# A change to a kernel

A Trainium2 kernel in raw Bass. Each change is traced through the code before it is run; then its result is given, and at the end why.

## The inputs

The reference program's inputs, by name, type and shape:

~~~text
L0_attn_a_x: float32 [8, 1024, 128]
L0_attn_a_Wqkv: float32 [384, 128]
L0_attn_a_bqkv: float32 [384]
L0_attn_a_gq: float32 [128]
L0_attn_a_gk: float32 [128]
L0_attn_a_Wout: float32 [128, 128]
L0_attn_a_bout: float32 [128]
L0_attn_a_gout: float32 [128]
L0_attn_b_time_decay: float32 [128]
L0_attn_b_time_first: float32 [128]
L0_attn_b_time_mix_k: float32 [1, 1, 128]
L0_attn_b_time_mix_v: float32 [1, 1, 128]
L0_attn_b_time_mix_r: float32 [1, 1, 128]
L0_attn_b_Wk: float32 [128, 128]
L0_attn_b_Wv: float32 [128, 128]
L0_attn_b_Wr: float32 [128, 128]
L0_attn_b_Wo: float32 [128, 128]
L0_ffn_Wr: float32 [8, 128]
L0_ffn_br: float32 [8]
L0_ffn_Wl1: float32 [8, 128, 512]
L0_ffn_bl1: float32 [8, 512]
L0_ffn_Wl2: float32 [8, 256, 128]
L0_ffn_bl2: float32 [8, 128]
L0_ffn_biases_N: float32 [8]
~~~

## The kernel

This version passes the check below. Parts that the changes do not touch are left out, as marked.

~~~python
from contextlib import ExitStack
import concourse.bass as bass
from concourse import mybir
F32 = mybir.dt.float32
F32R = mybir.dt.float32r
BF16 = mybir.dt.bfloat16
I32 = mybir.dt.int32
U32 = mybir.dt.uint32
ALU = mybir.AluOpType
ACT = mybir.ActivationFunctionType
AX = mybir.AxisListType
P = 128
BATCH, SEQ, D = 8, 1024, 128
TOKENS = BATCH * SEQ
TPC = 4
CHUNK = TPC * P
HALVES = SEQ // CHUNK
# ... lines 18 to 25 left out
XROWS = XPARTS * P
REGION = TOKENS + XROWS
# ... lines 28 to 41 left out
K_ID, K_TRI, K_BLOCK = 0, P, 2 * P
# ... lines 43 to 49 left out
V_DECAY, V_FIRST, V_MIXK, V_MIXV, V_MIXR = range(5)
def program(nc, x, cosine, sine, consts, w_qkv, w_out, g_qk, g_qk_swapped, g_out, bias_cols, w_router,
            router_rows, w_up, w_down, up_bias, down_bias, channel, w_k, w_v, w_r, w_o, out):
    with ExitStack() as ctx:
        def sb(name, shape, dt=F32):
            return ctx.enter_context(nc.sbuf_tensor(name, shape, dt))
        def sem(name):
            return ctx.enter_context(nc.semaphore(name))
        def sem2(name):
            return [sem(f"{name}{c}") for c in range(HALVES)]
# ... lines 60 to 62 left out
        x3_dram = dram("x3_dram", [TOKENS, D])
# ... lines 64 to 75 left out
        gqks_sb = sb("gqks_sb", [P, 2 * D])
        gout_sb = sb("gout_sb", [P, D])
# ... lines 78 to 83 stand in the diff
        ones_bf = sb("ones_bf", [P, P], BF16)
        tri_bf = sb("tri_bf", [P, P], BF16)
        ones8 = sb("ones8", [P, NE])
        ln_eps = sb("ln_eps", [P, 1])
        rms_eps = sb("rms_eps", [P, 1])
        ch_sb = sb("ch_sb", [P, 5])
        w_sb = sb("w_sb", [P, 1])
        exp_decay = sb("exp_decay", [P, 1])
# ... lines 92 to 95 left out
        wo_sb = sb("wo_sb", [P, D])
        tail_rows = sb("tail_rows", [P, ROW_W])
        ident = k_sb[:, K_ID:K_ID + P]
# ... lines 99 to 106 stand in the diff
        stats = halves("stats", [P, TPC, 6])
        moment = halves("moment", [P, TPC, 2])
        dev = halves("dev", [P, TPC])
        rstd = halves("rstd", [P, TPC])
        shift = halves("shift", [P, TPC])
        shift2 = halves("shift2_", [P, TPC])
        stats2 = halves("stats2_", [P, TPC, 6])
        moment2 = halves("moment2_", [P, TPC, 2])
        dev2 = halves("dev2_", [P, TPC])
        rstd2 = halves("rstd2_", [P, TPC])
        hffn_t = halves("hffn_t", [P, CHUNK])
# ... lines 118 to 121 left out
        rope2 = sb("rope2", [P, TPC, 2 * D])
# ... lines 123 to 176 left out
        result_row = [sb(f"result_row{i}", [P, XPARTS], I32) for i in range(SLOTS)]
        ytile = [sb(f"ytile{i}", [P, XPARTS, D]) for i in range(SLOTS)]
# ... lines 179 to 191 stand in the diff
        qf_t, attn_t = halves("qf_t", [P, CHUNK]), halves("attn_t", [P, CHUNK])
        pair2 = lambda name, shape, dt: [sb(f"{name}{i}", shape, dt) for i in range(2)]
# ... lines 194 to 196 left out
        expo = sb("expo", [P, 4, SEQ])
# ... lines 198 to 204 left out
        tiles4 = lambda a: a.rearrange("p (j n) -> p j n", j=TPC)
        ps_half = [bank[0], bank[1]]
# ... lines 207 to 217 left out
        ps_r = pair(0)
        ps_turn3 = bank[3]
        ps_k, ps_v = pair(4), pair(6)
# ... lines 221 to 224 left out
        x_loaded, xold_loaded, x_stored = sem2("x_loaded"), sem2("xold_loaded"), sem2("x_stored")
        var_ready, dev_ready, h_ready, h_turned, ht_ready = (
            sem2("var_ready"), sem2("dev_ready"), sem2("h_ready"), sem2("h_turned"), sem2("ht_ready"))
# ... lines 228 to 232 left out
        out_ready, outdev_ready, xres_ready = sem2("out_ready"), sem2("outdev_ready"), sem2("xres_ready")
        scale_ready, scale2_ready = sem2("scale_ready"), sem2("scale2_ready")
        var2_ready, dev2_ready, h2_ready, h2_turned, h2t_ready = (
            sem2("var2_ready"), sem2("dev2_ready"), sem2("h2_ready"), sem2("h2_turned"), sem2("h2t_ready"))
        score_ready, member_ready, rank_ready = sem("score_ready"), sem("member_ready"), sem("rank_ready")
        place_ready = sem("place_ready")
        queued = [sem2(f"queued{s}_") for s in range(2)]
        seen_ready, count_ready, tail_ready, tails_queued = (
            sem("seen_ready"), sem("count_ready"), sem("tail_ready"), sem("tails_queued"))
        table_ready, gate_in, gate_exp = sem("table_ready"), sem("gate_in"), sem("gate_exp")
        xtile_in = [sem(f"xtile_in{i}") for i in range(SLOTS)]
        xt_ready, bias_ready = sem("xt_ready"), sem("bias_ready")
        tile_up_in = [sem(f"tile_up_in{i}") for i in range(WSLOTS)]
        xtile_turned, up_ready, silu_ready, gated_ready = (
            sem("xtile_turned"), sem("up_ready"), sem("silu_ready"), sem("gated_ready"))
        y_ready, ytile_ready = sem("y_ready"), sem("ytile_ready")
        y_stored = [sem(f"y_stored{i}") for i in range(SLOTS)]
        results_in, place_taken = sem2("results_in"), sem("place_taken")
# ... lines 251 to 260 stand in the diff
        final_weighted, final_first, final_ready = sem("final_weighted"), sem("final_first"), sem("final_ready")
        block = ctx.enter_context(nc.Block())
        def rows(dram_ap, chunk):
            return dram_ap[bass.ds(chunk * CHUNK, CHUNK), :].rearrange("(j p) d -> p j d", p=P)
        FIRST, SECOND = 0, 1
        PLACE_STEPS = 3
        SCATTERS = 16 * TPC * TOPK
        def queued_by(batches):
            return batches * SCATTERS + 16
# ... lines 270 to 288 left out
        def _(sp):
# ... lines 290 to 303 left out
            def store(c, m, dst, row):
                sp.wait_ge(xres_ready[c], m)
                sp.dma_start(rows(dst, row * HALVES + c), xres[c][:]).then_inc(x_stored[c], 16)
            def tails(f):
                sp.wait_ge(tail_ready, f + 1)
                for e in range(NE):
                    row = sp.value_load(tail_i[0:1, e:e + 1], min_val=0, max_val=NE * REGION - XROWS)
                    sp.dma_start(queue_dram[bass.ds(row, XROWS), :].rearrange("(h p) w -> p h w", p=P),
                                 tail_rows[:, None, :].to_broadcast([P, XPARTS, ROW_W])).then_inc(tails_queued, 16)
            def experts(f):
                tails(f)
                for c in range(HALVES):
                    sp.wait_ge(queued[0][c], queued_by(BATCH // 2 + f * BATCH))
                    sp.wait_ge(queued[1][c], queued_by(BATCH // 2))
                sp.wait_ge(tails_queued, 16 * NE * (f + 1))
                sp.wait_ge(table_ready, f + 1)
                def load(t, i):
                    row = sp.value_load(tile_row[0:1, bass.ds(t, 1)], min_val=0, max_val=NE * REGION - XROWS)
                    sp.dma_start(xtile[i][:], queue_dram[bass.ds(row, XROWS), :].rearrange("(h p) w -> p h w", p=P)).then_inc(xtile_in[i], 16)
                for t in range(SLOTS):
                    load(t, t)
                def reload(n, i):
                    sp.wait_ge(gated_ready, done(f, n * STEP + i) + GATED_FIRST)
# ... lines 327 to 344 left out
            with sp.Fori(1, BATCH - 1) as m:
                for c in range(HALVES):
                    sp.wait_ge(h_ready[c], m + 1)
                    sp.dma_start(xin[c][:], rows(x, m * HALVES + (HALVES + c))).then_inc(x_loaded[c], 16)
                next_residual(m)
            next_residual(BATCH - 1)
            for c in range(HALVES):
                store(c, BATCH, x1_dram, BATCH - 1)
                sp.wait_ge(x_stored[c], 16 * (BATCH + 1))
                sp.dma_start(xin[c][:], rows(x1_dram, c)).then_inc(x_loaded[c], 16)
            experts(FIRST)
            def load_sums(m):
                for c in range(HALVES):
# ... lines 358 to 372 stand in the diff
            experts(SECOND)
            def load_final(i, chunk):
                load_results(chunk, final_y[i], final_in[i])
            def store_final(i, chunk):
                sp.dma_start(rows(out, chunk), final_out[i][:]).then_inc(out_stored[i], 16)
            for i in range(RING):
                load_final(i, i)
            with sp.Fori(1, CHUNKS // RING) as n:
                for i in range(RING):
                    sp.wait_ge(final_ready, n * RING + (i + 1 - RING))
# ... lines 383 to 390 left out
        def _(pool):
# ... lines 392 to 406 left out
            def scatter(m, s, paced):
                pool.wait_ge(place_ready, m)
                pool.sem_inc(place_taken, 1)
                for c in range(HALVES):
                    for j in range(TPC):
                        if paced and c + j:
                            pace(m, c * TPC + j)
                            pool.sem_inc(place_taken, 1)
                        for k in range(TOPK):
                            at = (c * TPC + j) * TOPK + k
                            nc.gpsimd.indirect_dma_start(
                                queue_dram, bass.IndirectOffsetOnAxis(ap=place_i[s][:, at:at + 1], axis=0),
                                hffn[s][c][:, j, :], None).then_inc(queued[s][c], 16)
# ... lines 420 to 435 left out
            for c in range(HALVES):
                for s in range(2):
                    pool.dma_start(queue_dram[bass.ds((2 * s + c + 1) * REGION - 1, 1), :], tail_rows[0:1, :]).then_inc(queued[s][c], 16)
            for i in range(SLOTS):
                pool.dma_start(result_dram[bass.ds(NO_RESULT + P + i, 1), :], tail_rows[0:1, 0:D]).then_inc(y_stored[i], 16)
            with pool.Fori(0, 2) as n:
                scatter(n * 2 + 1, 1, True)
                scatter(n * 2 + 2, 0, True)
            scatter(5, 1, True)
            scatter(6, 0, False)
# ... lines 446 to 472 stand in the diff
            step = [0]
            def begin():
                act.sem_clear(act_step)
                step[0] = 0
            def settle(ins):
                step[0] += 1
                ins.then_inc(act_step, 1)
                act.wait_ge(act_step, step[0])
# ... lines 481 to 486 stand in the diff
                    last = nc.scalar.activation(dst[c][:, j, 0:D], src[c][:, j, :], ACT.Identity, bias=shift[c][:, j:j + 1], scale=rstd[c][:, j:j + 1])
                last.then_inc(normed[c], 1)
            def copy_turned(c, m, done, src, dst, ready):
                act.wait_ge(done[c], m)
                nc.scalar.activation(dst, src, ACT.Copy).then_inc(ready[c], 1)
            def empty_qkv(m, tiles):
                for tile in tiles:
                    c, j = divmod(tile, TPC)
                    act.wait_ge(qkv_done, m * BT + (tile + 1 - BT))
                    nc.scalar.activation(qkv[c][:, j, 0:3 * D], ps_qkv[j % 2][:, 0:3 * D], ACT.Copy).then_inc(qkv_taken, 1)
# ... lines 497 to 511 left out
            def scale_relu(c, m):
                act.wait_ge(rotated_ready[c], m)
                act.wait_ge(qkrstd_ready[c], m)
                for half, dst, ready in ((1, kf[c], kf_ready[c]), (0, qf[c], qf_ready[c])):
                    for j in range(TPC):
                        last = nc.scalar.activation(dst[:, j, :], rotated[c][:, j, half * D:(half + 1) * D], ACT.Relu,
                                                    scale=qk_rstd[c][:, half, j:j + 1])
# ... lines 519 to 598 left out
            def weight(m):
                nc.scalar.activation(gate[:].rearrange("p (j k) -> p j k", k=TOPK),
                                     gate_all[:, bass.ds(m * BT - BT, BT), :], ACT.Copy).then_inc(gate_taken, 1)
                act.wait_ge(gate_taken, m)
                for c in range(HALVES):
                    act.wait_ge(results_in[c], m * 16)
                    weigh(back_x[c], gate[:, c * TPC * TOPK:(c + 1) * TPC * TOPK], weighted[c])
                act.wait_ge(weighted[HALVES - 1], m)
            def weight_final(n):
                nc.scalar.activation(gate4[:].rearrange("p (j k) -> p j k", k=TOPK),
                                     gate_all[:, bass.ds(n * (RING * TPC) - RING * TPC, RING * TPC), :], ACT.Copy).then_inc(gate_taken, 1)
                act.wait_ge(gate_taken, n + BATCH)
                for i in range(RING):
# ... lines 612 to 662 stand in the diff
                attention(m, m + 1, m + 2)
            attention(BATCH - 1, BATCH, None)
            attention(BATCH, None, None)
            plan(FIRST)
# ... lines 667 to 680 stand in the diff
            with act.Fori(1, CHUNKS // RING + 1) as n:
                weight_final(n)
        @block.tensor
        def _(pe):
# ... lines 685 to 688 left out
            def bias(dst, column, width, stop):
# ... lines 690 to 723 left out
            def turn_for_router(c, m, s):
                pe.wait_ge(h2_ready[c], m)
                turn(ps_half[c], hffn[s][c]).then_inc(h2_turned[c], 1)
            def scores(m):
                for c in range(HALVES):
                    pe.wait_ge(h2t_ready[c], m)
                    for j in range(TPC):
                        last = nc.tensor.matmul(ps_score[:, c * TPC + j, :], hffn_t[c][:, j * P:(j + 1) * P], wrouter_sb[:],
                                                start=True, stop=True)
                last.then_inc(score_ready, 1)
            def ranks(m):
                pe.wait_ge(member_ready, m)
                nc.tensor.matmul(ps_rank, tri_bf[:], member[:], start=True, stop=False)
                for j in range(BT - 1):
                    nc.tensor.matmul(ps_rank[:, j + 1:, :], ones_bf[:],
                                     member[:, j:j + 1, :].to_broadcast([P, BT - 1 - j, NE]), start=False, stop=False)
                nc.tensor.matmul(ps_rank, ones_bf[:], seen[:, None, :].to_broadcast([P, BT, NE]),
                                 start=False, stop=True).then_inc(rank_ready, 1)
# ... lines 742 to 820 left out
            def turn_in(m):
                for c in range(HALVES):
                    pe.wait_ge(h_ready[c], m)
                    if c:
                        pe.wait_ge(ht_ready[0], m)
                    turn(ps_turn3, hmix[c]).then_inc(h_turned[c], 1)
            def project(dst, i, halves=range(HALVES)):
                for c in halves:
                    part = dst[:, c * CHUNK:(c + 1) * CHUNK]
# ... lines 830 to 864 stand in the diff
                turn(ps_turn[c], hmix[c]).then_inc(h_turned[c], 1)
            pe.wait_ge(setup_done, 1)
# ... lines 867 to 870 left out
            with pe.Fori(0, BATCH // 2 - 1) as n:
                attention(n * 2 + 1, n * 2 + 2, n * 2 + 3, 1)
                attention(n * 2 + 2, n * 2 + 3, n * 2 + 4, 0)
            attention(BATCH - 1, BATCH, None, 1)
            attention(BATCH, None, None, 0)
# ... lines 876 to 887 stand in the diff
        def _(dve):
            step = [0]
            def begin():
                dve.sem_clear(dve_step)
                step[0] = 0
            def mark(ins):
                step[0] += 1
                ins.then_inc(dve_step, 1)
                return step[0]
            def need(count):
                dve.wait_ge(dve_step, count)
            def settle(ins):
                need(mark(ins))
# ... lines 901 to 910 left out
            def moments(src, stats, moment, ready):
                counted = []
                for c in both:
                    for j in range(TPC):
                        last = nc.vector.bn_stats(stats[c][:, j, :], src[c][:, j, :])
                    counted.append(mark(last))
                for c in both:
                    need(counted[c])
# ... lines 919 to 936 stand in the diff
                    dve.wait_ge(dev_ready[c], m)
                    inverted.append(mark(nc.vector.reciprocal(rstd[c][:], dev[c][:])))
                for c in both:
                    need(inverted[c])
                    for j in range(TPC):
                        last = nc.vector.tensor_scalar(dst[c][:, j, 0:D], src[c][:, j, :], moment[c][:, j, 0:1], rstd[c][:, j:j + 1],
                                                       ALU.subtract, ALU.mult)
                    last.then_inc(ready[c], 1)
            def normalise_in(m):
                normalise(m, xin, moment, dev_ready, dev, rstd, hmix, h_ready)
            def normalise_for_experts(m, s, before):
# ... lines 948 to 958 stand in the diff
                settle(nc.vector.tensor_tensor(biased[:], score[:], rows_sb[:, None, NE:2 * NE].to_broadcast([P, BT, NE]), ALU.add))
                nc.vector.tensor_copy(score_all[:, bass.ds(at, BT), :], score[:])
                for j in range(BT):
                    last = nc.vector.max(top8[:, j, :], biased[:, j, :])
                settle(last)
# ... lines 964 to 970 left out
                nc.vector.tensor_tensor(member[:], onehot[:, :, 0, :], onehot[:, :, 1, :], ALU.add).then_inc(member_ready, 1)
# ... lines 972 to 974 left out
            def place(m, s):
                dve.wait_ge(rank_ready, m)
                nc.vector.tensor_reduce(seen_new[:], member[:].rearrange("p j e -> p e j"), AX.X, ALU.add)
                nc.vector.tensor_tensor(place8[:], ps_rank, k_sb[:, None, K_REGION:K_REGION + NE].to_broadcast([P, BT, NE]), ALU.add).then_inc(place_step, 1)
                dve.wait_ge(place_step, m * PLACE_STEPS - 2)
                nc.vector.tensor_tensor(seen[:], seen[:], seen_new[:], ALU.add).then_inc(seen_ready, 1)
                nc.vector.tensor_tensor(picked[:], onehot[:], place8[:, :, None, :].to_broadcast([P, BT, TOPK, NE]), ALU.mult).then_inc(place_step, 1)
                dve.wait_ge(place_step, m * PLACE_STEPS - 1)
                nc.vector.tensor_reduce(place_f[:], picked[:], AX.X, ALU.add).then_inc(place_step, 1)
                dve.wait_ge(place_step, m * PLACE_STEPS)
                nc.vector.tensor_copy(place_i[s][:], place_f[:].rearrange("p j k -> p (j k)")).then_inc(place_ready, 1)
            def plan(f):
# ... lines 987 to 1008 left out
                settle(nc.vector.tensor_tensor(row_g, row_f, tile_at[0:1], ALU.add))
                nc.vector.tensor_scalar(tile_row[:], row_g, last_row[0:1, :], None, ALU.min).then_inc(table_ready, 1)
                settle(nc.vector.tensor_reduce(top_all[:], score_all[:], AX.X, ALU.max))
                nc.vector.tensor_tensor(small_a, score_all[:], top_all[:, :, None].to_broadcast([P, TILES, NE]), ALU.subtract).then_inc(gate_in, 1)
# ... lines 1013 to 1018 stand in the diff
                settle(nc.vector.reciprocal(gate_sum[:], gate_sum[:]))
                nc.vector.tensor_tensor(gate_all[:], gate_w[:], gate_sum[:, :, None].to_broadcast([P, TILES, TOPK]), ALU.mult).then_inc(gates_ready, 1)
# ... lines 1021 to 1104 left out
            def attention(done, turned, ahead, s=0, before=0):
# ... lines 1106 to 1111 left out
                if ahead is not None:
                    for c in both:
                        dve.wait_ge(x_loaded[c], ahead * 16)
# ... lines 1115 to 1119 left out
                if turned is not None:
                    dve.wait_ge(vk_ready, turned)
                    nc.vector.tensor_tensor(state[:, 0:D], ps_vk[:, 0:D], k_sb[:, K_BLOCK:K_BLOCK + P], ALU.mult)
                    nc.vector.tensor_scalar(state[:, D:RES_W], k_sb[:, K_HEAD:K_HEAD + HEADS], ps_vk[:, D:D + 1], None, ALU.mult).then_inc(state_ready, 1)
                if ahead is not None:
                    rotate(0, ahead)
                if done is not None:
# ... lines 1127 to 1148 stand in the diff
                nc.vector.tensor_tensor(ev, expo[:, 3, :], ps_v, ALU.mult).then_inc(ev_ready, 1)
            def states(row):
# ... lines 1151 to 1160 stand in the diff
                den_done = mark(nc.vector.tensor_tensor(y_den, expo[:, 0, :], den[:, before], ALU.mult))
                need(num_done)
                nc.vector.tensor_tensor(y_num, y_num, y_b, ALU.add)
# ... lines 1164 to 1195 stand in the diff
            moments(xin, stats, moment, var_ready)
            nc.vector.memset(ones_bf[:], 1.0)
# ... lines 1198 to 1223 left out
            for c in range(HALVES):
                dve.sem_inc(x_stored[c], 16)
# ... lines 1226 to 1235 left out
            attention(BATCH - 1, BATCH, None, 1, BATCH // 2 - 1)
            attention(BATCH, None, None, 0, BATCH // 2 - 1)
# ... lines 1238 to 1253 stand in the diff
            for chunk in range(CHUNKS):
                n, i = divmod(chunk, RING)
# ... lines 1256 to 1264 left out
                nc.vector.tensor_tensor(final_out[i][:], final_out[i][:], y[:, :, 1, :], ALU.add).then_inc(final_ready, 1)
def kernel(**inputs):
# ... lines 1267 to 1284 left out
    part, feature = np.arange(P), np.arange(D)
# ... lines 1286 to 1319 left out
~~~

## The check

Each version is built for the chip and then run in the instruction-level simulator with its race detector on. The run must end, and the outputs must be finite and agree with the reference within bounds. A version can fail by a data race, a semaphore race, a deadlock, NaN or inf, wrong values, a read of memory that it has not written, or a refusal by the build. The simulator fills memory that was never written with NaN and refuses most reads of bytes that still belong to an earlier tile.

## Change 1, to the kernel above

~~~diff
--- before.py
+++ after.py
@@ -78,6 +78,7 @@
         rope_c = sb("rope_c", [P, SEQ // P, 2 * D])
         rope_s = sb("rope_s", [P, SEQ // P, 2 * D])
         bias_sb = sb("bias_sb", [P, B_ALL // P])
+        neg_w, neg_first = sb("neg_w", [P, 1]), sb("neg_first", [P, 1])
         bias_left = sb("bias_left", [P, B_ALL // P])
         bias_parts = sb("bias_parts", [P, 3, B_ALL // P], BF16)
         bias_rows = sb("bias_rows", [P, B_ALL], BF16)
@@ -99,8 +100,8 @@
         halves = lambda name, shape, dt=F32: [sb(f"{name}{c}", shape, dt) for c in range(HALVES)]
         xin = halves("xin", [P, TPC, D])
         xold = halves("xold", [P, TPC, D])
-        xsum = xold
         xmid = halves("xmid", [P, TPC, D])
+        xsum = [xold, xmid]
         xres = halves("xres", [P, TPC, D])
         hmix = halves("hmix", [P, TPC, D])
         hffn = [halves(f"hffn{s}_", [P, TPC, ROW_W]) for s in range(2)]
@@ -179,13 +180,12 @@
         back_x = [qkv[c][:].rearrange("p j n -> p (j n)")[:, 0:TPC * TOPK * D].rearrange("p (m d) -> p m d", d=D) for c in range(HALVES)]
         gate = sb("gate", [P, BT * TOPK])
         gate4 = sb("gate4", [P, RING * TPC * TOPK])
-        final_out = xsum + xmid
+        final_out = xold + xmid
         hseq = sb("hseq", [P, 1 + SEQ])
         top = sb("top", [P, 1 + SEQ])
         y_num, y_den = (rope_c[:, i * TPC:(i + 1) * TPC, :].rearrange("p j n -> p (j n)") for i in range(2))
         y_b, e_r = (rope_s[:, i * TPC:(i + 1) * TPC, :].rearrange("p j n -> p (j n)") for i in range(2))
         gap, ev = (a[:].rearrange("p j n -> p (j n)") for a in rotated)
-        gap_past = rope2[:].rearrange("p j n -> p (j n)")
         rwkv = squares[:].rearrange("p a j n -> p (a j n)")
         hmix_t = halves("hmix_t", [P, CHUNK])
         qf, attn = halves("qf", [P, TPC, D]), halves("attn", [P, TPC, D])
@@ -251,10 +251,10 @@
         gates_ready, gate_taken, weighted, first_added, xsum_ready = (
             sem("gates_ready"), sem("gate_taken"), sem2("weighted"), sem2("first_added"), sem2("xsum_ready"))
         k_ready, v_ready, r_ready = sem("k_ready"), sem("v_ready"), sem("r_ready")
-        past_expo, past_ex, now_expo, gap_ready, now_ex, er_ready = (
-            sem("past_expo"), sem("past_ex"), sem("now_expo"), sem("gap_ready"), sem("now_ex"), sem("er_ready"))
+        past_ex, gap_ready, now_ex, er_ready = sem("past_ex"), sem("gap_ready"), sem("now_ex"), sem("er_ready")
+        clamped, den_ready, root_ready, inverted = sem("clamped"), sem("den_ready"), sem("root_ready"), sem("inverted")
         ev_ready = sem("ev_ready")
-        xold_copied = sem2("xold_copied")
+        summed = sem2("summed")
         rwkv_ready, mixed_ready = sem2("rwkv_ready"), sem2("mixed_ready")
         final_in, out_stored = ([sem(f"{name}{i}") for i in range(RING)] for name in ("final_in", "out_stored"))
         final_x_in = sem("final_x_in")
@@ -358,15 +358,17 @@
                     sp.wait_ge(xsum_ready[c], m)
                     sp.dma_start(xin[c][:], rows(x1_dram, m * HALVES + c)).then_inc(x_loaded[c], 16)
                     load_results(m * HALVES + c, back_x[c], results_in[c])
+            def store_sums(b):
+                for c in range(HALVES):
+                    store(c, b + BATCH, x3_dram, b - 1)
             load_sums(1)
-            with sp.Fori(BATCH + 1, 2 * BATCH - 1) as m:
-                load_sums(m - (BATCH - 1))
-                for c in range(HALVES):
-                    store(c, m, x3_dram, m - (1 + BATCH))
+            load_sums(2)
+            with sp.Fori(1, BATCH - 2) as b:
+                store_sums(b)
+                load_sums(b + 2)
+            for b in range(BATCH - 2, BATCH + 1):
+                store_sums(b)
             for c in range(HALVES):
-                store(c, 2 * BATCH - 1, x3_dram, BATCH - 2)
-            for c in range(HALVES):
-                store(c, 2 * BATCH, x3_dram, BATCH - 1)
                 sp.wait_ge(x_stored[c], 16 * (2 * BATCH + 1))
             for chunk in range(CHUNKS):
                 sp.dma_start(final_x[chunk], rows(x3_dram, chunk)).then_inc(final_x_in, 16)
@@ -446,27 +448,31 @@
             scatter(7, 1, False)
             scatter(8, 0, False)
             experts(FIRST)
-            def combine(c, m):
-                pool.wait_ge(x_loaded[c], m * 16 + 16 * BATCH)
-                pool.wait_ge(weighted[c], m)
+            def combine(c, b, s):
+                pool.wait_ge(x_loaded[c], b * 16 + 16 * BATCH)
+                pool.wait_ge(weighted[c], b)
                 y = back_x[c].rearrange("p (j k) d -> p j k d", k=TOPK)
-                nc.gpsimd.tensor_tensor(xsum[c][:], xin[c][:], y[:, :, 0, :], ALU.add).then_inc(first_added[c], 1)
-                pool.wait_ge(first_added[c], m)
-                nc.gpsimd.tensor_tensor(xsum[c][:], xsum[c][:], y[:, :, 1, :], ALU.add).then_inc(xsum_ready[c], 1)
-            def next_sums(m):
-                for c in range(HALVES):
-                    pool.wait_ge(xold_copied[c], m)
-                    pool.wait_ge(h_ready[c], m + BATCH)
+                total = xsum[s][c]
+                nc.gpsimd.tensor_tensor(total[:], xin[c][:], y[:, :, 0, :], ALU.add).then_inc(first_added[c], 1)
+                pool.wait_ge(first_added[c], b)
+                nc.gpsimd.tensor_tensor(total[:], total[:], y[:, :, 1, :], ALU.add).then_inc(xsum_ready[c], 1)
+            def sums(b, s):
+                for c in range(HALVES):
+                    pool.wait_ge(summed[c], b - 2)
                     pool.sem_inc(place_taken, 1)
-                    combine(c, m + 1)
-            for c in range(HALVES):
-                combine(c, 1)
-            next_sums(1)
-            with pool.Fori(BATCH + 1, 2 * BATCH - 1) as m:
-                next_sums(m - (BATCH - 1))
-                scatter(m, 0, False)
-            scatter(2 * BATCH - 1, 0, False)
-            scatter(2 * BATCH, 0, False)
+                    combine(c, b, s)
+            for b in (1, 2):
+                for c in range(HALVES):
+                    combine(c, b, b % 2)
+            sums(3, 1)
+            with pool.Fori(0, 2) as n:
+                sums(n * 2 + 4, 0)
+                scatter(n * 2 + (1 + BATCH), 1, False)
+                sums(n * 2 + 5, 1)
+                scatter(n * 2 + (2 + BATCH), 0, False)
+            sums(BATCH, 0)
+            for b in range(BATCH - 3, BATCH + 1):
+                scatter(b + BATCH, b % 2, False)
             experts(SECOND)
         @block.scalar
         def _(act):
@@ -481,6 +487,9 @@
             def deviations(c, m, var, moment, dev, ready):
                 act.wait_ge(var[c], m)
                 nc.scalar.activation(dev[c][:], moment[c][:, :, 1], ACT.Sqrt, bias=ln_eps[:, 0:1]).then_inc(ready[c], 1)
+            def inverse_deviations(c, m, var, moment, rstd, ready):
+                act.wait_ge(var[c], m)
+                nc.scalar.activation(rstd[c][:], moment[c][:, :, 1], ACT.Abs_reciprocal_sqrt, bias=ln_eps[:, 0:1]).then_inc(ready[c], 1)
             def normalise(c, ready, count, src, rstd, shift, dst, normed):
                 act.wait_ge(ready[c], count)
                 for j in range(TPC):
@@ -612,51 +621,72 @@
                     act.wait_ge(final_in[i], n * 16)
                     weigh(final_y[i], gate4[:, i * TPC * TOPK:(i + 1) * TPC * TOPK], final_weighted, 1, TOPK)
                 act.wait_ge(final_weighted, n * RING)
-            def way_in(m):
-                for c in range(HALVES):
-                    deviations(c, m, var_ready, moment, dev, dev_ready)
-                for c in range(HALVES):
-                    normalise(c, scale_ready, m - BATCH, xsum, rstd, shift, hmix, h_ready)
-                for c in range(HALVES):
-                    act.wait_ge(h_turned[c], m)
-                    nc.scalar.activation(hseq[:, 1 + c * CHUNK:1 + (c + 1) * CHUNK], ps_turn3, ACT.Copy).then_inc(ht_ready[c], 1)
-            def keep_sums(m, before):
-                for c in range(HALVES):
-                    act.wait_ge(xsum_ready[c], m)
-                    if before is not None:
-                        act.wait_ge(mixed_ready[c], before)
-                    nc.scalar.activation(xmid[c][:], xsum[c][:], ACT.Copy).then_inc(xold_copied[c], 1)
-            def exponentials(m):
-                act.wait_ge(past_expo, m)
-                nc.scalar.activation(expo[:, 2:4, :], expo[:, 2:4, :], ACT.Exp).then_inc(past_ex, 1)
-                act.wait_ge(now_expo, m)
-                nc.scalar.activation(expo[:, 0, :], gap, ACT.Relu)
-                nc.scalar.activation(expo[:, 1, :], gap, ACT.Relu, scale=-1.0).then_inc(gap_ready, 1)
-                act.wait_ge(gap_ready, m)
+            def normalise_in(b, s):
+                for c in range(HALVES):
+                    inverse_deviations(c, b + BATCH, var_ready, moment, rstd, dev_ready)
+                for c in range(HALVES):
+                    normalise(c, scale_ready, b, xsum[s], rstd, shift, hmix, h_ready)
+            def sequence(c, b):
+                act.wait_ge(h_turned[c], b + BATCH)
+                nc.scalar.activation(hseq[:, 1 + c * CHUNK:1 + (c + 1) * CHUNK], ps_turn3, ACT.Copy).then_inc(ht_ready[c], 1)
+            def clamp_past(b):
+                act.wait_ge(gap_ready, b)
+                nc.scalar.activation(expo[:, 2, :], gap, ACT.Relu, bias=neg_w[:, 0:1])
+                nc.scalar.activation(expo[:, 3, :], gap, ACT.Relu, bias=w_sb[:, 0:1], scale=-1.0).then_inc(clamped, 1)
+            def exponentials(b):
+                act.wait_ge(clamped, b * 2 - 1)
+                nc.scalar.activation(expo[:, 2:4, :], expo[:, 2:4, :], ACT.Exp, scale=-1.0).then_inc(past_ex, 1)
+                nc.scalar.activation(expo[:, 0, :], gap, ACT.Relu, bias=ch_sb[:, V_FIRST:V_FIRST + 1])
+                nc.scalar.activation(expo[:, 1, :], gap, ACT.Relu, bias=neg_first[:, 0:1], scale=-1.0).then_inc(clamped, 1)
+                act.wait_ge(clamped, b * 2)
                 nc.scalar.activation(expo[:, 0:2, :], expo[:, 0:2, :], ACT.Exp, scale=-1.0).then_inc(now_ex, 1)
-                act.wait_ge(r_ready, m)
+                act.wait_ge(r_ready, b)
                 nc.scalar.activation(e_r, ps_r, ACT.Exp, scale=-1.0).then_inc(er_ready, 1)
-            def mixing(m, ahead, weighed):
-                both = range(HALVES)
+            def invert(b):
+                act.wait_ge(den_ready, b)
+                for c in range(HALVES):
+                    part = y_den[:, c * CHUNK:(c + 1) * CHUNK]
+                    nc.scalar.activation(part, part, ACT.Abs_reciprocal_sqrt).then_inc(root_ready, 1)
+                for c in range(HALVES):
+                    part = y_den[:, c * CHUNK:(c + 1) * CHUNK]
+                    act.wait_ge(root_ready, b * HALVES + (c + 1 - HALVES))
+                    nc.scalar.activation(part, part, ACT.Square).then_inc(inverted, 1)
+            def normalise_routed(c, b, s, before):
+                act.wait_ge(queued[s][c], queued_by(before))
+                normalise(c, scale2_ready, b, xres, rstd2, shift2, hffn[s], h2_ready)
+            def route(b, s, before, between):
+                for c in range(HALVES):
+                    between(c)
+                    normalise_routed(c, b, s, before)
+                for c in range(HALVES):
+                    copy_turned(c, b + BATCH, h2_turned, ps_half[c], hffn_t[c][:], h2t_ready)
+            def deviations_routed(b):
+                for c in range(HALVES):
+                    inverse_deviations(c, b + BATCH, var2_ready, moment2, rstd2, dev2_ready)
+            def mixing(b, s, before, routed=True, ahead=True, weighed=True):
+                def next_sequence(c):
+                    if ahead:
+                        sequence(c, b + 1)
+                if routed:
+                    deviations_routed(b - 1)
                 if ahead:
-                    way_in(m + 1)
+                    normalise_in(b + 1, 1 - s)
+                if routed:
+                    route(b - 1, 1 - s, before, next_sequence)
+                else:
+                    for c in range(HALVES):
+                        next_sequence(c)
+                invert(b)
                 if weighed:
-                    weight(m - (BATCH - 2))
-                for c in both:
-                    act.wait_ge(mixed_ready[c], m - BATCH)
-                    act.wait_ge(x_stored[c], m * 16)
+                    weight(b + 2)
+                if ahead:
+                    clamp_past(b + 1)
+                for c in range(HALVES):
+                    act.wait_ge(mixed_ready[c], b)
+                    act.wait_ge(x_stored[c], (b + BATCH) * 16)
                     nc.scalar.activation(xres[c][:], tiles4(ps_half[c]), ACT.Copy).then_inc(xres_ready[c], 1)
                 if ahead:
-                    keep_sums(m - (BATCH - 1), m - BATCH)
-                for c in both:
-                    deviations(c, m, var2_ready, moment2, dev2, dev2_ready)
-                for c in both:
-                    act.wait_ge(queued[0][c], queued_by(m - (1 + BATCH // 2)))
-                    normalise(c, scale2_ready, m - BATCH, xres, rstd2, shift2, hffn[0], h2_ready)
-                for c in both:
-                    copy_turned(c, m, h2_turned, ps_half[c], hffn_t[c][:], h2t_ready)
-                if ahead:
-                    exponentials(m - (BATCH - 1))
+                    exponentials(b + 1)
             attention(None, None, 1)
             attention(None, 1, 2)
             with act.Fori(1, BATCH - 1) as m:
@@ -667,14 +697,21 @@
             experts(FIRST)
             act.wait_ge(gates_ready, 1)
             weight(1)
-            way_in(BATCH + 1)
-            keep_sums(1, None)
+            normalise_in(1, 1)
+            for c in range(HALVES):
+                sequence(c, 1)
             weight(2)
+            clamp_past(1)
             exponentials(1)
-            with act.Fori(BATCH + 1, 2 * BATCH - 1) as m:
-                mixing(m, True, True)
-            mixing(2 * BATCH - 1, True, False)
-            mixing(2 * BATCH, False, False)
+            mixing(1, 1, None, routed=False)
+            with act.Fori(0, 2) as n:
+                mixing(n * 2 + 2, 0, n + BATCH // 2)
+                mixing(n * 2 + 3, 1, n + BATCH // 2)
+            mixing(6, 0, 6)
+            mixing(7, 1, 6, weighed=False)
+            mixing(8, 0, 7, ahead=False, weighed=False)
+            deviations_routed(8)
+            route(8, 0, 7, lambda c: None)
             plan(SECOND)
             experts(SECOND)
             act.wait_ge(gates_ready, 2)
@@ -830,35 +867,42 @@
                     nc.tensor.matmul(part, wnow_sb[:, i, :], hseq[:, 1 + c * CHUNK:1 + (c + 1) * CHUNK], start=True, stop=False)
                     last = nc.tensor.matmul(part, wpast_sb[:, i, :], hseq[:, c * CHUNK:(c + 1) * CHUNK], start=False, stop=True)
                 return last
-            def mix_keys(m):
-                for c in range(HALVES):
-                    pe.wait_ge(ht_ready[c], m)
-                project(ps_k, 0).then_inc(k_ready, 1)
-            def mixing(m, ahead):
+            def keys(c, b):
+                pe.wait_ge(ht_ready[c], b + BATCH)
+                return project(ps_k, 0, (c,))
+            def mixing(b, s, routed=True, ahead=True):
                 both = range(HALVES)
-                pe.wait_ge(er_ready, m - BATCH)
-                for c in both:
-                    pe.wait_ge(xold_copied[c], m - BATCH)
-                    nc.tensor.matmul(ps_half[c], ident, xmid[c][:].rearrange("p j d -> p (j d)"), start=True, stop=False)
                 if ahead:
-                    turn_in(m + 1)
-                    mix_keys(m + 1)
-                for c in both:
-                    pe.wait_ge(rwkv_ready[c], m - BATCH)
+                    turn_in(b + (1 + BATCH))
+                    keys(0, b + 1)
+                pe.wait_ge(er_ready, b)
+                if routed:
+                    turn_for_router(0, b + (BATCH - 1), 1 - s)
+                if ahead:
+                    keys(1, b + 1).then_inc(k_ready, 1)
+                if routed:
+                    turn_for_router(1, b + (BATCH - 1), 1 - s)
+                    scores(b + (BATCH - 1))
+                for c in both:
+                    pe.wait_ge(xsum_ready[c], b)
+                    nc.tensor.matmul(ps_half[c], ident, xsum[s][c][:].rearrange("p j d -> p (j d)"),
+                                     start=True, stop=False).then_inc(summed[c], 1)
+                for c in both:
+                    pe.wait_ge(rwkv_ready[c], b)
                     for j in range(TPC):
                         tile = slice(c * CHUNK + j * P, c * CHUNK + (j + 1) * P)
-                        done = nc.tensor.matmul(tiles4(ps_half[c])[:, j, :], rwkv[:, tile], wo_sb[:], start=False, stop=(j == TPC - 1))
-                    done.then_inc(mixed_ready[c], 1)
+                        last = nc.tensor.matmul(tiles4(ps_half[c])[:, j, :], rwkv[:, tile], wo_sb[:], start=False, stop=(j == TPC - 1))
+                    last.then_inc(mixed_ready[c], 1)
                 if ahead:
-                    project(ps_v, 1).then_inc(v_ready, 1)
-                for c in both:
-                    turn_for_router(c, m, 0)
-                scores(m)
+                    project(ps_v, 1, (0,))
+                if routed:
+                    ranks(b + (BATCH - 1))
                 if ahead:
-                    project(ps_r, 2, (0,))
-                ranks(m)
-                if ahead:
-                    project(ps_r, 2, (1,)).then_inc(r_ready, 1)
+                    project(ps_v, 1, (1,)).then_inc(v_ready, 1)
+                    for c in both:
+                        pe.wait_ge(xres_ready[c], b + BATCH)
+                        last = project(ps_r, 2, (c,))
+                    last.then_inc(r_ready, 1)
             pe.wait_ge(consts_in, 16 * len(FIRST_USED))
             for c in range(HALVES):
                 pe.wait_ge(h_ready[c], 1)
@@ -876,12 +920,21 @@
             plan(FIRST)
             experts(FIRST)
             turn_in(BATCH + 1)
-            mix_keys(BATCH + 1)
+            keys(0, 1)
+            keys(1, 1).then_inc(k_ready, 1)
             project(ps_v, 1).then_inc(v_ready, 1)
             project(ps_r, 2).then_inc(r_ready, 1)
-            with pe.Fori(BATCH + 1, 2 * BATCH) as m:
-                mixing(m, True)
-            mixing(2 * BATCH, False)
+            mixing(1, 1, routed=False)
+            with pe.Fori(0, 2) as n:
+                mixing(n * 2 + 2, 0)
+                mixing(n * 2 + 3, 1)
+            mixing(6, 0)
+            mixing(7, 1)
+            mixing(8, 0, ahead=False)
+            for c in range(HALVES):
+                turn_for_router(c, 2 * BATCH, 0)
+            scores(2 * BATCH)
+            ranks(2 * BATCH)
             plan(SECOND)
             experts(SECOND)
         @block.vector
@@ -919,18 +972,14 @@
                     for j in range(TPC):
                         last = nc.vector.bn_aggr(moment[c][:, j, :], stats[c][:, j, :])
                     last.then_inc(ready[c], 1)
-            def scales(m, moment, dev_ready, dev, rstd, shift, ready):
-                inverted = []
+            def scales(m, moment, dev_ready, rstd, shift, ready):
                 for c in both:
                     dve.wait_ge(dev_ready[c], m)
-                    inverted.append(mark(nc.vector.reciprocal(rstd[c][:], dev[c][:])))
-                for c in both:
-                    need(inverted[c])
                     nc.vector.scalar_tensor_tensor(shift[c][:], moment[c][:, :, 0], -1.0, rstd[c][:], ALU.mult, ALU.mult).then_inc(ready[c], 1)
             def scales_in(m):
-                scales(m, moment, dev_ready, dev, rstd, shift, scale_ready)
+                scales(m, moment, dev_ready, rstd, shift, scale_ready)
             def scales_for_experts(m):
-                scales(m, moment2, dev2_ready, dev2, rstd2, shift2, scale2_ready)
+                scales(m, moment2, dev2_ready, rstd2, shift2, scale2_ready)
             def normalise(m, src, moment, dev_ready, dev, rstd, dst, ready):
                 inverted = []
                 for c in both:
@@ -948,11 +997,11 @@
                 for c in both:
                     dve.wait_ge(queued[s][c], queued_by(before))
                 normalise(m, xres, moment2, dev2_ready, dev2, rstd2, hffn[s], h2_ready)
-            def choose(m, f, s):
+            def choose(m, f, s, before=0):
                 at = m * BT - (1 + f * BATCH) * BT
                 for c in both:
                     if f == SECOND:
-                        dve.wait_ge(queued[0][c], queued_by(m - (1 + BATCH // 2)))
+                        dve.wait_ge(queued[s][c], queued_by(before))
                     nc.vector.tensor_copy(hffn[s][c][:, :, D], k_sb[:, bass.ds(at + (K_TOKEN + c * TPC), TPC)])
                 dve.wait_ge(score_ready, m)
                 settle(nc.vector.tensor_tensor(score[:], ps_score, rows_sb[:, None, 0:NE].to_broadcast([P, BT, NE]), ALU.add))
@@ -1013,6 +1062,8 @@
                 dve.wait_ge(gate_exp, f + 1)
                 if f == FIRST:
                     nc.vector.tensor_scalar(w_sb[:], exp_decay[:], -1.0, None, ALU.mult)
+                    nc.vector.tensor_copy(neg_w[:], exp_decay[:])
+                    nc.vector.tensor_scalar(neg_first[:], ch_sb[:, V_FIRST:V_FIRST + 1], -1.0, None, ALU.mult)
                 settle(nc.vector.tensor_tensor(big, onehot_all[:], small_a[:, :, None, :].to_broadcast([P, TILES, TOPK, NE]), ALU.mult))
                 settle(nc.vector.tensor_reduce(gate_w[:], big, AX.X, ALU.add))
                 settle(nc.vector.tensor_tensor(gate_sum[:], gate_w[:, :, 0], gate_w[:, :, 1], ALU.add))
@@ -1127,22 +1178,17 @@
                     choose(done, FIRST, s)
                     begin()
                     place(done, s)
-            def way_in_moments(m):
-                for c in both:
-                    dve.wait_ge(xsum_ready[c], m - BATCH)
-                moments(xsum, stats, moment, var_ready)
+            def way_in_moments(b, s):
+                for c in both:
+                    dve.wait_ge(xsum_ready[c], b)
+                moments(xsum[s], stats, moment, var_ready)
             before, after = slice(0, SEQ), slice(1, 1 + SEQ)
             def maxima(row):
                 dve.wait_ge(k_ready, row)
                 return mark(nc.vector.tensor_tensor_scan(top[:, after], w_sb[:].to_broadcast([P, SEQ]), ps_k, top[:, 0:1], ALU.add, ALU.max))
-            def exponents(row, scanned):
+            def gaps(row, scanned):
                 need(scanned)
-                settle(nc.vector.scalar_tensor_tensor(gap_past, top[:, before], w_sb[:, 0:1], ps_k, ALU.add, ALU.subtract))
-                nc.vector.tensor_scalar(expo[:, 2, :], gap_past, 0.0, None, ALU.min)
-                nc.vector.tensor_scalar(expo[:, 3, :], gap_past, -1.0, 0.0, ALU.mult, ALU.min).then_inc(past_expo, 1)
-                nc.vector.scalar_tensor_tensor(gap, ps_k, ch_sb[:, V_FIRST:V_FIRST + 1], top[:, before],
-                                               ALU.add, ALU.subtract).then_inc(now_expo, 1)
-                dve.wait_ge(now_expo, row)
+                nc.vector.tensor_tensor(gap, ps_k, top[:, before], ALU.subtract).then_inc(gap_ready, 1)
             def weighted_values(row):
                 dve.wait_ge(past_ex, row)
                 dve.wait_ge(v_ready, row)
@@ -1151,10 +1197,9 @@
                 dve.wait_ge(ev_ready, row)
                 return (mark(nc.vector.tensor_tensor_scan(num[:, after], expo[:, 2, :], ev, num[:, 0:1], ALU.mult, ALU.add)),
                         mark(nc.vector.tensor_tensor_scan(den[:, after], expo[:, 2, :], expo[:, 3, :], den[:, 0:1], ALU.mult, ALU.add)))
-            def own_values(row):
+            def outputs(row, num_done, den_done):
                 dve.wait_ge(now_ex, row)
                 nc.vector.tensor_tensor(y_b, expo[:, 1, :], ps_v, ALU.mult)
-            def outputs(row, num_done, den_done):
                 need(num_done)
                 num_done = mark(nc.vector.tensor_tensor(y_num, expo[:, 0, :], num[:, before], ALU.mult))
                 need(den_done)
@@ -1164,32 +1209,35 @@
                 need(den_done)
                 settle(nc.vector.tensor_tensor(y_den, y_den, expo[:, 1, :], ALU.add))
                 dve.wait_ge(er_ready, row)
-                settle(nc.vector.scalar_tensor_tensor(y_den, e_r, 1.0, y_den, ALU.add, ALU.mult))
+                nc.vector.scalar_tensor_tensor(y_den, e_r, 1.0, y_den, ALU.add, ALU.mult).then_inc(den_ready, 1)
+            def divided(row):
                 for c in both:
                     part = slice(c * CHUNK, (c + 1) * CHUNK)
-                    settle(nc.vector.reciprocal(y_den[:, part], y_den[:, part]))
+                    dve.wait_ge(inverted, row * HALVES + (c + 1 - HALVES))
                     nc.vector.tensor_tensor(rwkv[:, part], y_num[:, part], y_den[:, part], ALU.mult).then_inc(rwkv_ready[c], 1)
-            def mixing(m, ahead, two_ahead):
-                scans = states(m - BATCH)
-                own_values(m - BATCH)
+            def mixing(b, s, before, routed=True, ahead=True, two_ahead=True):
+                begin()
+                weighted_values(b)
+                scans = states(b)
+                if routed:
+                    scales_for_experts(b + (BATCH - 1))
                 if ahead:
-                    scales_in(m + 1)
-                outputs(m - BATCH, *scans)
+                    scales_in(b + (1 + BATCH))
+                outputs(b, *scans)
                 if ahead:
-                    scanned = maxima(m - (BATCH - 1))
-                for c in both:
-                    dve.wait_ge(xres_ready[c], m)
+                    scanned = maxima(b + 1)
+                divided(b)
+                if ahead:
+                    gaps(b + 1, scanned)
+                if routed:
+                    choose(b + (BATCH - 1), SECOND, 1 - s, before)
+                for c in both:
+                    dve.wait_ge(xres_ready[c], b + BATCH)
                 moments(xres, stats2, moment2, var2_ready)
-                scales_for_experts(m)
-                if ahead:
-                    exponents(m - (BATCH - 1), scanned)
+                if routed:
+                    place(b + (BATCH - 1), 1 - s)
                 if two_ahead:
-                    way_in_moments(m + 2)
-                choose(m, SECOND, 0)
-                begin()
-                if ahead:
-                    weighted_values(m - (BATCH - 1))
-                place(m, 0)
+                    way_in_moments(b + 2, s)
             begin()
             for c in both:
                 dve.wait_ge(x_loaded[c], 16)
@@ -1238,16 +1286,21 @@
             plan(FIRST)
             experts(FIRST)
             begin()
-            way_in_moments(BATCH + 1)
+            way_in_moments(1, 1)
             scales_in(BATCH + 1)
-            exponents(1, maxima(1))
-            way_in_moments(BATCH + 2)
+            gaps(1, maxima(1))
+            way_in_moments(2, 0)
+            mixing(1, 1, None, routed=False)
+            with dve.Fori(0, 2) as n:
+                mixing(n * 2 + 2, 0, n + BATCH // 2)
+                mixing(n * 2 + 3, 1, n + BATCH // 2)
+            mixing(6, 0, 6)
+            mixing(7, 1, 6, two_ahead=False)
+            mixing(8, 0, 7, ahead=False, two_ahead=False)
             begin()
-            weighted_values(1)
-            with dve.Fori(BATCH + 1, 2 * BATCH - 1) as m:
-                mixing(m, True, True)
-            mixing(2 * BATCH - 1, True, False)
-            mixing(2 * BATCH, False, False)
+            scales_for_experts(2 * BATCH)
+            choose(2 * BATCH, SECOND, 0, 7)
+            place(2 * BATCH, 0)
             plan(SECOND)
             experts(SECOND)
             dve.wait_ge(final_x_in, 16 * CHUNKS)
~~~

### Trace

**Step 1. The diff, hunk by hunk.**
- 78: new [P,1] tiles `neg_w`, `neg_first`.
- 99: `xsum` becomes `[xold, xmid]`, two slots by batch parity.
- 179: `final_out` keeps the same tiles, and `gap_past` goes.
- 251: semaphores `past_expo`, `now_expo`, `xold_copied` go; `clamped`, `den_ready`, `root_ready`, `inverted`, `summed` come.
- 358 (SP): stores and loads are reordered.
- 446 (Pool): `combine` and `sums` take a slot; the second-pass scatters alternate s = 1, 0.
- 481, 612, 667 (ACT): `Abs_reciprocal_sqrt` replaces Sqrt plus reciprocal; clamps move to ACT; routing lags one batch.
- 830, 876 (PE): routing of b-1 inside `mixing(b)`; `summed` added.
- 919 to 1238 (DVE): reciprocals removed, `gaps`, `divided`, and `choose`/`place` for b-1 with slot 1-s.

**Step 2. Exponent algebra.** `gap` is now k - top. Row 2 is exp(-relu(gap + neg_w)), with `neg_w` = `exp_decay` = -w, so it is exp(min(0, top + w - k)), the old value. Row 3 uses relu(-gap + w), giving exp(min(0, k - top - w)), also the old value. Rows 0 and 1 add first and -first. All four agree. The new [P,1] tiles are written by DVE before `gates_ready`, and ACT waits `gates_ready` 1 before reading them.

**Step 3. SP trips.** `load_sums(1)`, `load_sums(2)`, then b = 1..5 gives 3..7, so 1..7 as before. Stores are b = 1..5, then 6, 7, 8. `store(c, b + 8, x3_dram, b - 1)` gives rows 0..7. ACT's wait `(b + BATCH) * 16` is met after b+7 stores plus the initial 16, which matches.

**Step 4. xsum slots.** Can Pool overwrite a slot still read? `sums(b)` waits `summed[c]` at b-2. PE increments that after waiting `er_ready` b-2, which ACT gives after `normalise_in(b-2)`, itself behind the DVE moments. All three readers are covered. Parities: sums 3→1, 4→0, 5→1, 6→0, 7→1, 8→0; `way_in_moments(b + 2, s)` and `normalise_in(b + 1, 1 - s)` agree.

**Step 5. Banks 0 and 1.** `ps_r` and `ps_half` appear to share them (`pair` is left out). `turn_for_router` comes after `er_ready` b. The ident matmul follows `scores`, which waits `h2t_ready` for both halves. `project(ps_r, 2, (c,))` waits `xres_ready`. `ps_k` is rewritten only after `h_ready` b+2, which ACT gives after `clamp_past(b+1)` waited `gap_ready`. `ps_v` is rewritten after `rwkv_ready` b. These are ordered. The bank of `ps_score` and `ps_rank` is not printed; even if shared, `scores(b)` lies behind `place(b-2)` through `var_ready` or `scale2_ready`.

**Step 6. Buffers on ACT and DVE.** `y_den`: `den_ready` b, then `root_ready` at 2b-1 and 2b, then `inverted` at 2b-1 and 2b. Counts per batch are two, so these match. `e_r` is rewritten after `invert(b)` waited `den_ready`. `gap` is rewritten by DVE after `now_ex` b. Expo rows are rewritten behind `gap_ready` b+1, after every DVE read of batch b. `rstd` written by ACT is read back behind `scale_ready`. `begin()` opens each `mixing`; the visible marks before it were all needed by then (`moments` needs both, `gaps` needs the scan).

**Step 7. Mid-loop progress, b = 4.** PE: `turn_in(13)` needs `h_ready`; ACT `normalise_in(5)` needs `scale_ready` 5; DVE gives it after `states(4)` and `scales_for_experts(11)`; those need `past_ex` 4, `v_ready` 4 and `dev2_ready` 11, all issued earlier. `sequence` and `normalise_routed` alternate on ACT in an order that suits PE. No cycle shows inside the loop.

**Step 8. Queue counts inside the loop.** `SCATTERS` is 16·4·TOPK; `place`'s "j k" and the two summed slices y[...,0], y[...,1] make TOPK 2, hence 128 per batch and half. The first pass puts four batches in each of `queued[0]`, `queued[1]`. `mixing(2, 0, 4)` routes batch 1 into slot 1, needing 4. `mixing(4, 0, 5)` routes 3 into slot 1, needing 5. `mixing(6, 0, 6)` routes 5, needing 6. `mixing(8, 0, 7)` routes 7, needing 7; `route(8, 0, 7)` needs b2, b4, b6 on top of 4. Each is reachable: `scatter(9, 1)` comes before slot 1 is needed again, and so on.

**Step 9. Who else waits on `queued`?** SP's `experts(f)` is printed and untouched by any hunk:
`sp.wait_ge(queued[0][c], queued_by(BATCH // 2 + f * BATCH))`
`sp.wait_ge(queued[1][c], queued_by(BATCH // 2))`.
For f = SECOND = 1 the first asks for `queued_by(12)` = 12·128 + 16 = 1552. The old Pool code scattered all eight second-pass batches with s = 0, so 4 + 8 = 12 was right. The new Pool code is `scatter(n * 2 + (1 + BATCH), 1, False)` and `scatter(n * 2 + (2 + BATCH), 0, False)` for n = 0, 1, then `scatter(b + BATCH, b % 2, False)` for b = 5..8. Slot 0 receives batches 10, 12, 14, 16 and slot 1 receives 9, 11, 13, 15.

Final `queued[0][c]` = 8·128 + 16 = 1040. It stays 512 short of 1552. Could another increment fill it? The printed ones are the scatter and the single 16 from the setup DMA. The old count met 12 batches exactly with those, and the `before` values of the new code agree with 8 per slot. So none is left over.

**Step 10. Consequence.** SP stops in `experts(SECOND)` after its tails, before `load(t, t)`. No xtile reaches the second expert pass, so `xtile_in` never rises and PE, ACT and DVE wait behind it; final results never load. The Trainium skill's page on debugging hangs names an unsatisfiable set of semaphore waits as a usual cause. The second line, `queued_by(4)` for slot 1, is also below slot 1's new total, but the first wait on SP already blocks before that matters.

**Step 11. Remaining places.** `place_taken` is incremented a different number of times (12 instead of 14 in the sums); no wait on it is printed, so it is left open. `Abs_reciprocal_sqrt` then Square gives 1/y for positive y; its accuracy is not stated by the Trainium skill, though it warns about Rsqrt. That would show only at the end, which is not reached.

**Step 12. Weighing.** The mixing loop looks ordered. The stale count in SP's `experts` is certain on every schedule: 1552 is awaited and 1040 arrives. Expected first failure: the run hangs at the start of the second expert pass.

Verdict before the run: it deadlocks (chance of passing: 3 in 100).

### Result

The version deadlocked.

~~~text
DeadlockException: Deadlock detected!
simulate(): machine quiescent with 15 timeline(s) still parked — deadlock:
  The program has branches, so an instruction said to be still to come may never run.
  Core 0: SP is stuck at I-957 (EventSemaphore, just before kernel.py:321): queued0_0 (Sem178) is 1040 and must be >= 1552. Everything found on this core that adds to it has run; PL I-2426 (DMACopy, kernel.py:419) is the last in program order.
  Core 0: ACT is stuck at I-3872 (Activation, kernel.py:578): xtile_turned (Sem201) is 72 and must be >= 73. PE I-6074 (Matmult, kernel.py:828) would add 1, but comes 1 instruction after I-6073, where PE is stuck; 23 more instructions would add to it.
  Core 0: DVE is stuck at I-9360 (EventSemaphore, just before kernel.py:1077): xtile_in0 (Sem189) is 192 and must be >= 208. SP I-973 (DMACopy, kernel.py:322) would
~~~

## Trying a fix

Step 9 found it: SP waits for `queued0_0` to reach 1552, but eight slot-0 batches give 1040. ACT's `xtile_turned` and DVE's `xtile_in0` (message cut there) wait downstream. Slot 0's count in `experts` must become four batches per pass; slot 1's stale 528 is brought to 1040 in the same way.

~~~diff
--- before.py
+++ after.py
@@ -314,6 +314,6 @@
                 tails(f)
                 for c in range(HALVES):
-                    sp.wait_ge(queued[0][c], queued_by(BATCH // 2 + f * BATCH))
-                    sp.wait_ge(queued[1][c], queued_by(BATCH // 2))
+                    sp.wait_ge(queued[0][c], queued_by(BATCH // 2 + f * (BATCH // 2)))
+                    sp.wait_ge(queued[1][c], queued_by(BATCH // 2 + f * (BATCH // 2)))
                 sp.wait_ge(tails_queued, 16 * NE * (f + 1))
                 sp.wait_ge(table_ready, f + 1)
~~~

Both waits ask for 528 in the first pass and 1040 in the second, exactly what each slot receives, so SP can load and every second-pass row has landed first. No space is added. The remaining risk lies in what the deadlock hid: the second expert pass, the reuse of `xold` and `xmid` as `final_out`, and the accuracy of `Abs_reciprocal_sqrt`. The mixing loop already ran through, which makes a pass likely. Chance of passing: 87 in 100.

The patched version passed the check.

The pass confirms that SP's count for slot 0 was what stopped the second expert pass (slot 1's old count of 528 was too low to block), and that `xold`, `xmid` and `Abs_reciprocal_sqrt` hold up under this check; the patched version was not run on a chip. The patch cures the fault and gives up nothing: every part of the change stays. The higher count for slot 1 was tested only together with slot 0's, so its necessity is not shown.

## Why change 1 failed

A wait for at least a count never passes when the count lies above everything that the program adds to the semaphore. The rule comes from the wait itself and from SP's stuck line in the message. Before the change, Pool's second-pass scatters all used s = 0, which made SP's uneven pair of counts right. A chip would hang too (not run).

The trace in hindsight. The forecast was right. Step 9 decided it by asking who else waits on `queued` and comparing the final total with the count awaited; the message prints both. Step 8's inferred TOPK of 2 is borne out by that total. Step 10 named a second stale count, slot 1's `queued_by(BATCH // 2)`. The failing run never tests it, and the patched version removes it.

Step 5 rested partly on left-out bank assignments and step 11 left `place_taken` open. The patched version keeps both, and keeps `Abs_reciprocal_sqrt`, so the check accepts them; that settles nothing about the chip.

To carry over. When a change moves increments from one semaphore to another, as here between two buffer slots, recompute the total of each and compare it with all waits on it, including those in functions that the diff does not touch.
